# A change to a kernel

A Trainium2 kernel in raw Bass. Each change is traced through the code before it is run; then its result is given, and at the end why.

## The kernel

This version passes the check below. Parts that the changes do not touch are left out, as marked.

~~~python
from contextlib import ExitStack
import concourse.bass as bass
from concourse import mybir
ALU = mybir.AluOpType
ACT = mybir.ActivationFunctionType
F32 = mybir.dt.float32
F32R = mybir.dt.float32r
BF16 = mybir.dt.bfloat16
U32 = mybir.dt.uint32
AX = mybir.AxisListType
ds = bass.ds
P = 128
# ... lines 13 to 28 left out
):
    B, T, D = x.shape
    O = gate_up.shape[1]
    I = ctx_w.shape[2]
    E, _, DFF = w1.shape
    TOPK = 2
    TT = T // P
    KD = D // P
    KI = I // P
# ... lines 38 to 53 stand in the diff
            return stack.enter_context(nc.sbuf_tensor(name, shape, dt))
        def sem(name):
            return ctx.enter_context(nc.semaphore(name))
        def each(name):
            return [sem(f"{name}{b}") for b in range(B)]
        slot = [ctx.enter_context(nc.psum_tensor(f"slot{i}", [P, 2, 512], F32)) for i in range(4)]
# ... lines 60 to 70 stand in the diff
        SLOTS = [uses.split() for uses in SLOT_USES]
        ALL_DRAINED = [len(uses) for uses in SLOTS]
        def place(use):
            for i, uses in enumerate(SLOTS):
# ... lines 75 to 82 stand in the diff
        neg_half = sb("neg_half", [P, 4])
        half = sb("half", [P, 4])
        euler = sb("euler", [P, TOPK * NT])
        gwt_hi = sb("gwt_hi", [P, KD, E], F32R)
        gwt_lo = sb("gwt_lo", [P, KD, E], F32R)
# ... lines 88 to 95 left out
        lk = sb("lk", [P, TOPK, NT])
        lmax = sb("lmax", [P, NT])
        lsub = sb("lsub", [P, TOPK, NT])
        lexp = sb("lexp", [P, TOPK, NT])
# ... lines 100 to 116 stand in the diff
        var_e = [batch_sb(f"var_e{c}_", [P, TT]) for c in (1, 2)]
        rstd = [batch_sb(f"rstd{c}_", [P, TT]) for c in (1, 2)]
        nmean = [batch_sb(f"nmean{c}_", [P, TT]) for c in (1, 2)]
        nmr = [batch_sb(f"nmr{c}_", [P, TT]) for c in (1, 2)]
        peak = [batch_sb("peak_x", [P, 2, KD]), batch_sb("peak_a", [P, 2, KI])]
        clip = batch_sb("clip", [P, 2, KD])
        crec = batch_sb("crec", [P, KD])
        ratio = batch_sb("ratio", [P, KD])
        sroot = batch_sb("sroot", [P, KD])
        smooth = batch_sb("smooth", [P, 2, KD])
# ... lines 127 to 149 stand in the diff
        filled = [sem(f"filled{i}") for i in range(4)]
        drained = [sem(f"drained{i}") for i in range(4)]
        dve_link = sem("dve_link")
        pool_link = sem("pool_link")
        gwt_ps, gwt_ready = sem("gwt_ps"), sem("gwt_ready")
        var_ready, rstd_ready, nmr_ready = each("var_ready"), each("rstd_ready"), each("nmr_ready")
        xn_ready, xn2_ready = each("xn_ready"), each("xn2_ready")
        ratio_ready, root_ready, smooth_ready = each("ratio_ready"), each("root_ready"), each("smooth_ready")
        srow_ready, wmul_ready = each("srow_ready"), each("wmul_ready")
# ... lines 159 to 178 stand in the diff
            sp.dma_start(gw_rows, gate_w).then_inc(gw_load, 16)
            def load_x(b):
                sp.dma_start(res[:, b * TT:(b + 1) * TT, :], x_v[b]).then_inc(x_load[b], 16)
            def load_w(b):
                sp.dma_start(wv[b][:, :, :], wt_v[b]).then_inc(w_load[b], 16)
# ... lines 184 to 191 left out
            for b in range(B):
                sp.dma_start(cv[b][:, :, :], cx_v[b]).then_inc(c_load[b], 16)
            sp.wait_ge(top_ready, 1)
# ... lines 195 to 228 stand in the diff
            for j in range(TT):
                sp.wait_ge(y_free, before + (B - 1) * TT + j + 1)
                sp.dma_start(out_v[B - 1, :, j, :], res[:, (B - 1) * TT + j, :]).then_inc(stored, 16)
            sp.wait_ge(stored, 16 * (B - 1 + TT))
        @block.gpsimd
        def _(pool):
            g = nc.gpsimd
            g.memset(ident[:, :], 0.0).then_inc(pool_link, 1)
# ... lines 237 to 321 left out
            add_residual(2, 1)
            add_residual(3, 0)
# ... lines 324 to 332 stand in the diff
            pe.wait_ge(consts_ready, 1)
            pe.wait_ge(gw_load, 16)
            for k in range(KD):
                last = t.transpose(bank[7][:, k * E:(k + 1) * E], gw_rows[:, k * P:(k + 1) * P], ident[0:E, 0:E])
            last.then_inc(gwt_ps, 1)
            pe.wait_ge(gwt_ready, 1)
            def fill(use):
                i, n = place(use)
                if n:
                    pe.wait_ge(drained[i], n)
                return slot[i], filled[i]
            def emptied(use):
                i, n = place(use)
                pe.wait_ge(drained[i], n + 1)
            def raw_weight(b, h):
                pe.wait_ge(w_load[b], 16)
                ps, full = fill(f"w.{b}.{h}")
                for k in range(H):
                    for j in range(OT):
                        at = (H * h + k) * P
                        last = t.transpose(ps[:, k, j * P:(j + 1) * P], wv[b][:, j, at:at + P], ident[:, :])
                last.then_inc(full, 1)
            def raw_context(b):
# ... lines 356 to 360 left out
                last.then_inc(full, 1)
# ... lines 362 to 387 left out
            def rounded_w(b, c, h):
# ... lines 389 to 395 left out
                last.then_inc(full, 1)
            def scale_row(b, c):
# ... lines 398 to 401 left out
                last.then_inc(full, 1)
            def product(b, c, h):
# ... lines 404 to 408 left out
                for j in range(H):
                    at = (H * h + j) * P
                    for k in range(n):
                        last = t.matmul(ps[:, j, :], xq[b][:, k, at:at + P], wq[b][:, k, :],
                                        start=(k == 0), stop=(k == n - 1))
                last.then_inc(full, 1)
            def gated(b):
                ps, full = fill(f"a.{b}")
                for j in range(TT):
                    pe.wait_ge(a_ready[b], j + 1)
                    for k in range(KI):
                        last = t.transpose(ps[:, k, j * P:(j + 1) * P], xv[b][:, j, k * P:(k + 1) * P], ident[:, :])
                last.then_inc(full, 1)
            def normed2(b, h):
                ps, full = fill(f"y.{b}.{h}")
                for j in range(TT):
                    pe.wait_ge(xn2_ready[b], j + 1)
                    for k in range(H):
                        at = (H * h + k) * P
# ... lines 428 to 442 stand in the diff
                ps, full = fill("e")
                t.matmul(ps[:, 0, 0:E], logit_sum[:, 0:1].to_broadcast([E, P]), ident[0:E, 0:E],
                         start=True, stop=True).then_inc(full, 1)
            def logit_columns():
                for i in range(4):
                    pe.wait_ge(drained[i], ALL_DRAINED[i])
                for n in range(NT):
                    last = t.transpose(bank[3][:, n * E:(n + 1) * E],
                                       wsc_row[n // TT][0:E, n % TT * P:(n % TT + 1) * P], ident[0:E, 0:E])
                last.then_inc(logcol_ps, 1)
# ... lines 453 to 541 left out
            normed2(3, 1)
            router(2)
# ... lines 544 to 595 stand in the diff
            def normalise(b, c):
                act.wait_ge(nmr_ready[b], c)
                for j in range(TT):
                    s.activation(xv[b][:, j, :], res[:, b * TT + j, :], ACT.Identity, bias=nmr[c - 1][b][:, j:j + 1],
                                 scale=rstd[c - 1][b][:, j:j + 1]).then_inc(xn_ready[b] if c == 1 else xn2_ready[b], 1)
            sums = [0]
            def summed(ins):
                sums[0] += 1
                ins.then_inc(mom_link, 1)
                act.wait_ge(mom_link, sums[0])
            def moments(b, c):
                act.wait_ge(x_load[b], 16)
                for j in range(TT):
                    ins = s.activation(xv[b][:, j, :], res[:, b * TT + j, :], ACT.Identity,
# ... lines 610 to 612 left out
                for j in range(TT):
                    ins = s.activation(xv[b][:, j, :], res[:, b * TT + j, :], ACT.Square,
                                       bias=nmean[0][b][:, j:j + 1], accum_out=mv[b][:, j, 1:2])
# ... lines 616 to 618 left out
            def drain(use):
                i, n = place(use)
                act.wait_ge(filled[i], n + 1)
                return slot[i], drained[i]
            def keep_smooth_row(b, c):
                n = D if c == 1 else I
                ps, _ = drain(f"r{c}.{b}")
                s.copy(rows[b][:, 0:n], ps[:, 1, 0:n]).then_inc(srow_ready[b], 1)
            def round_x(b, c):
                n = D if c == 1 else I
                act.wait_ge(xscale_ready[b], c)
                for j in range(TT):
                    v = xv[b][:, j, 0:n]
                    s.activation(v, v, ACT.Copy, bias=ROUND, scale=rscale[b][:, 0, j:j + 1]).then_inc(xr_ready[b], 1)
            def integers_x(b, c, h):
                act.wait_ge(wmul_ready[b], OT * c)
                ps, empty = drain(f"xq{c}.{b}.{h}" if c == 1 else f"xq2.{b}")
                s.activation(xq[b][:, H * h:H * h + H, :], ps[:, :, :], ACT.Copy, bias=-ROUND).then_inc(empty, 1)
            def integers_w(b, c, h):
                ps, empty = drain(f"wq{c}.{b}.{h}" if c == 1 else f"wq2.{b}")
                s.activation(wq[b][:, H * h:H * h + H, :], ps[:, :, :], ACT.Copy, bias=-ROUND).then_inc(empty, 1)
            def keep_scale_row(b, c):
                ps, empty = drain(f"s{c}.{b}")
                s.copy(wsc_row[b][:, :], ps[:, 0, :]).then_inc(empty, 1)
            def gate(b, h):
                i, n = place(f"p1.{b}.{h}")
# ... lines 645 to 662 stand in the diff
            moments(1, 1)
            normalise(0, 1)
# ... lines 665 to 713 left out
            integers_x(1, 2, 0)
            gate(3, 1)
# ... lines 716 to 723 stand in the diff
            keep_scale_row(2, 2)
            keep_logits(0)
            round_x(3, 2)
            keep_scale_row(3, 2)
# ... lines 728 to 772 stand in the diff
            chain = [0]
            def link(ins):
                chain[0] += 1
                ins.then_inc(dve_link, 1)
                dve.wait_ge(dve_link, chain[0])
# ... lines 778 to 780 left out
            v.tensor_tensor(gwt_lo[:, :, :], g_ps, gwt_hi[:, :, :].bitcast(F32), ALU.subtract).then_inc(gwt_ready, 1)
            def drain(use):
                i, n = place(use)
                dve.wait_ge(filled[i], n + 1)
                return slot[i], drained[i]
            def emptied(use):
                i, n = place(use)
                dve.wait_ge(drained[i], n + 1)
            def moments(b, c):
# ... lines 790 to 800 left out
                v.tensor_scalar(var_e[c - 1][b][:, :], mv[b][:, :, 1], LN_EPS, None, ALU.add).then_inc(var_ready[b], 1)
# ... lines 802 to 837 left out
            def smooth_x(b, c):
                n = D if c == 1 else I
                dve.wait_ge(srow_ready[b], c)
                ps, empty = drain(f"r{c}.{b}")
                row = ps[:, 0:1, 0:n].to_broadcast([P, TT, n])
                m = xv[b][:, :, 0:n]
                v.tensor_tensor(m, m, row, ALU.mult).then_inc(empty, 1)
# ... lines 845 to 849 left out
            def dequant(b, c, h):
                emptied(f"s{c}.{b}")
                ps, empty = drain(f"p{c}.{b}.{h}")
                dst = xv[b] if c == 1 else wv[b]
                for j in range(H):
                    ins = v.scalar_tensor_tensor(out=dst[:, H * h + j, :], in0=ps[:, j, :],
                                                 scalar=scale[b][:, 0, H * h + j:H * h + j + 1], in1=wsc_row[b][:, :],
# ... lines 857 to 867 stand in the diff
                v.tensor_reduce(logit_sum[:, :], logit_part[:, :], AX.X, ALU.add).then_inc(sum_ready, 1)
                ps, empty = drain("e")
                v.tensor_copy(sum_row[:, :], ps[:, 0, 0:E]).then_inc(empty, 1)
# ... lines 871 to 873 left out
            def pick_logits():
# ... lines 875 to 880 left out
                for k in range(TOPK):
                    link(v.tensor_tensor(picked[:, :, :], cols,
                                         onehot[:, k:k + 1, :].to_broadcast([P, NT, E]), ALU.mult))
                    link(v.tensor_reduce(lk[:, k, :], picked[:, :, :], AX.X, ALU.add))
# ... lines 885 to 897 stand in the diff
            amax_w(1, 0)
# ... lines 899 to 972 left out
            keep_lo(2, 1)
# ... lines 974 to 1030 stand in the diff
def kernel(**inputs):
    import numpy as np
# ... lines 1033 to 1036 left out
    for name in _INS:
        a = np.ascontiguousarray(inputs[name])
        arrays[f"in_{name}"] = a
        args.append(nc.dram_tensor(f"in_{name}", a.shape, mybir.dt.from_np(a.dtype), kind="ExternalInput").ap())
    args.append(nc.dram_tensor("out_x", _OUT, F32, kind="ExternalOutput").ap())
# ... lines 1042 to 1044 left out
~~~

## The check

Each version is built for the chip and then run in the instruction-level simulator with its race detector on. The run must end, and the outputs must be finite and agree with the reference within bounds. A version can fail by a data race, a semaphore race, a deadlock, NaN or inf, wrong values, a read of memory that it has not written, or a refusal by the build. The simulator fills memory that was never written with NaN and refuses most reads of bytes that still belong to an earlier tile. The race detector takes semaphore waits and drains, with what follows from them, as order. Queue order serves between TensorE's matmuls and transposes, except in the row-tile case below; on another engine it does not order a compute instruction's write after an earlier compute instruction's read, whatever the distance. It also counts as data races, when nothing orders them, two engines on one PSUM bank and 32-partition quadrant, reads included; two matmuls from different row tiles of one tiling mode into one bank and quadrant; and two Pool instructions in which different Q7 cores both read or both write the same 16 partitions, the cores being counted from each operand's start partition. A wait on an engine's compute instruction covers its earlier compute instructions. Most reads of SBUF or PSUM bytes last written under another tensor's name are refused, padding included.

## Change 1, to the kernel above

~~~diff
--- before.py
+++ after.py
@@ -38,16 +38,17 @@
     OT = O // P
     H = KD // 2
     NT = B * TT
-    FT = 4
-    GROUPS = DFF // (FT * P)
-    PAIRS = TOPK * GROUPS // 2
+    FW = 2 * P
+    EP = DFF // FW
+    PAIRS = TOPK * EP
+    NU = PAIRS * 2
     assert O == 2 * I and T == 512 and D == 512 and OT == TT == KD == 4
     x_v = x.rearrange("b (p j) d -> b p j d", j=TT)
     out_v = out.rearrange("b (p j) d -> b p j d", j=TT)
     wt_v = gate_up.rearrange("b (j p) d -> b p j d", p=P)
     cx_v = ctx_w.rearrange("b (j p) i -> b p j i", p=P)
-    w1_v = w1.rearrange("e (k p) (u f) -> e u p k f", p=P, f=P)
-    w2_v = w2.rearrange("e (u f) d -> e u f d", f=P)
+    w1_v = w1.rearrange("e (k p) (u f) -> e u p k f", p=P, f=FW)
+    w2_v = w2.rearrange("e (u r f) d -> e u f r d", r=2, f=P)
     b1_v = b1.rearrange("e (u f) -> e u f", f=P)
     with ExitStack() as ctx:
         def sb(name, shape, dt=F32, stack=ctx):
@@ -60,11 +61,11 @@
         bank = [slot[i // 2][:, i % 2, :] for i in range(8)]
         SLOT_USES = (
             ("w.3.0 c.1 x.2.1 p1.0.1 wq1.1.0 x.3.1 a.0 r1.3 p1.2.1 s1.3 wq1.3.0 xq1.3.1 p1.3.0 wq2.1 c.3 a.3 xq2.2 "
-             "r2.3 s2.3 wq2.3 p2.3.0 y.1.1 y.2.1 r.2 "),
+             "r2.3 s2.3 wq2.3 p2.3.0 y.1.1 y.2.1 r.2 e "),
             ("w.2.0 w.3.1 x.2.0 xq1.0.0 wq1.0.0 x.3.0 wq1.1.1 xq1.2.0 xq1.2.1 wq1.2.1 c.2 wq1.3.1 xq2.1 p2.1.0 "
-             "y.0.0 wq2.2 r.0 p2.2.1 p2.3.1 y.1.0 y.2.0 "),
+             "y.0.0 wq2.2 r.0 p2.2.1 p2.3.1 y.1.0 y.2.0 r.3 "),
             ("w.0.1 w.1.0 x.0.1 x.1.1 w.2.1 s1.0 r1.1 xq1.1.0 xq1.1.1 s1.1 p1.1.0 wq1.2.0 s1.2 p1.2.0 xq2.0 s2.0 "
-             "p2.0.0 a.2 s2.1 p2.1.1 xq2.3 r.1 y.3.1 r.3 e "),
+             "p2.0.0 a.2 s2.1 p2.1.1 xq2.3 r.1 y.3.1 "),
             ("w.0.0 w.1.1 x.0.0 x.1.0 r1.0 c.0 xq1.0.1 wq1.0.1 p1.0.0 r1.2 p1.1.1 r2.0 xq1.3.0 a.1 wq2.0 r2.1 "
              "p2.0.1 p1.3.1 r2.2 y.0.1 s2.2 p2.2.0 y.3.0 "),
         )
@@ -75,8 +76,11 @@
                 if use in uses:
                     return i, uses.index(use)
         res = sb("res", [P, NT, D])
-        xt_hi = sb("xt_hi", [P, KD, B * T], F32R)
-        xt_lo = sb("xt_lo", [P, KD, B * T], F32R)
+        N_OP = 14
+        B11H, B11L, B21H, B21L, B22H, B22L, T1H, T1L, T3H, T3L, T2H, T2L, T4L, T4H = range(N_OP)
+        HI_AT = ((B11H, B21H), (T1L, B22H))
+        LO_AT = ((B11L, B21L), (T3L, B22L))
+        FULL_AT = ((T2H, T4H), (T1H, T3H))
         ident = sb("ident", [P, P])
         ones = sb("ones", [P, P])
         iota8 = sb("iota8", [P, E])
@@ -100,17 +104,18 @@
         lden = sb("lden", [P, NT])
         lrec = sb("lrec", [P, NT])
         rw = sb("rw", [P, PAIRS, NT])
-        b1_rows = sb("b1_rows", [TOPK * GROUPS * FT, P])
+        b1_rows = sb("b1_rows", [NU, P])
         gelu_warm = sb("gelu_warm", [P, 1])
-        b1_col = sb("b1_col", [P, TOPK * GROUPS * FT])
+        b1_col = sb("b1_col", [P, NU])
+        b1_now = sb("b1_now", [P, 2])
         early = ExitStack()
         def batch_sb(name, shape, dt=F32):
             return [sb(f"{name}{b}", shape, dt, early) for b in range(B)]
+        xf = [sb(f"xf{tp}", [P, N_OP, H * T], F32, early) for tp in range(2)]
+        def part(tp, i, n=1):
+            return xf[tp][:, i:i + n, :].rearrange("p o t -> p (o t)")
         wv = batch_sb("wv", [P, OT, D])
         cv = batch_sb("cv", [P, OT, I])
-        xq = batch_sb("xq", [P, KD, T], BF16)
-        xv = batch_sb("xv", [P, TT, D])
-        wq = batch_sb("wq", [P, KD, O], BF16)
         wsc_row = batch_sb("wsc_row", [P, O])
         stats = batch_sb("stats", [P, TT, 6])
         mv = batch_sb("mv", [P, TT, 2])
@@ -127,23 +132,40 @@
         rmax = batch_sb("rmax", [P, 2, TT])
         scale = batch_sb("scale", [P, 2, TT])
         rscale = batch_sb("rscale", [P, 2, TT])
-        rows = [xq[b][:, :, :].bitcast(F32).rearrange("p k t -> p (k t)") for b in range(B)]
         gw_rows = wsc_row[0][0:E, :]
+        XV_AT = ((B11H, 2), (B21H, 2), (B22H, 2), (T2L, 2))
+        XQ_AT = (T2H, T1H, T3H, T2L)
+        WQ_AT = (T4H, T1L, T3L, T4L)
+        xv = [part(1, i, n).rearrange("p (j d) -> p j d", j=TT) for i, n in XV_AT]
+        rows = [part(0, i) for i in XQ_AT]
+        xq = [part(0, i).bitcast(BF16).rearrange("p (k t) -> p k t", k=KD) for i in XQ_AT]
+        wq = [part(0, i).bitcast(BF16).rearrange("p (k o) -> p k o", k=KD) for i in WQ_AT]
         early.close()
-        raw1 = sb("raw1", [P, FT, KD, P])
-        raw2 = sb("raw2", [P, FT, D])
-        w1_hi, w1_lo, w2_hi, w2_lo = [], [], [], []
-        def weight_set(h):
-            w1_hi.append(sb(f"w1_hi{h}", [P, FT, KD, P], F32R))
-            w1_lo.append(sb(f"w1_lo{h}", [P, FT, KD, P], F32R))
-            w2_hi.append(sb(f"w2_hi{h}", [P, FT, D], F32R))
-            w2_lo.append(sb(f"w2_lo{h}", [P, FT, D], F32R))
-        weight_set(0)
-        hid = [sb(f"hid{h}", [P, T]) for h in range(2)]
-        h_hi = [sb(f"h_hi{h}", [P, T], F32R) for h in range(2)]
-        h_lo = [sb(f"h_lo{h}", [P, T], F32R) for h in range(2)]
+        xo = [sb(f"xo{tp}", [P, N_OP, H, T], F32R) for tp in range(2)]
+        def whole(tp, i):
+            return xo[tp][:, i, :, :].rearrange("p k t -> p (k t)")
+        raw1 = sb("raw1", [P, KD, FW])
+        raw2 = sb("raw2", [P, 2, D])
+        ssum = sb("ssum", [P, 4, H, P])
+        a_hi = sb("a_hi", [P, 7, H, P], F32R)
+        a_lo = sb("a_lo", [P, 7, H, P], F32R)
+        w2_hi = sb("w2_hi", [P, 2, D], F32R)
+        w2_lo = sb("w2_lo", [P, 2, D], F32R)
         b2_row = sb("b2_row", [P, TOPK, D])
-        weight_set(1)
+        h_hi = sb("h_hi", [P, 4, T], F32R)
+        h_lo = sb("h_lo", [P, 4, T], F32R)
+        e1 = sb("e1", [P, T])
+        e2 = sb("e2", [P, T])
+        e3 = sb("e3", [P, T])
+        hid11 = sb("hid11", [P, T])
+        hid = (hid11, e3, e1, e2)
+        def block_a(f, h):
+            return raw1[:, H * h:H * h + H, f * P:f * P + P]
+        A11, A12, A21, A22 = block_a(0, 0), block_a(0, 1), block_a(1, 0), block_a(1, 1)
+        S1, S2, S3, S4 = (ssum[:, i, :, :] for i in range(4))
+        A_OF = (A11, S2, A12, S3, S1, A22, S4)
+        T_ORDER = (1, 3, 4, 5)
+        B_OF = ((B11H, B11L), (T2H, T2L), (B21H, B21L), (T3H, T3L), (T1H, T1L), (T4H, T4L), (B22H, B22L))
         consts_ready = sem("consts_ready")
         x_load, w_load, c_load, gw_load = each("x_load"), each("w_load"), each("c_load"), sem("gw_load")
         mom_link = sem("mom_link")
@@ -159,20 +181,24 @@
         xscale_ready, wscale_ready = each("xscale_ready"), each("wscale_ready")
         xr_ready, wr_ready = each("xr_ready"), each("wr_ready")
         silu_ready, a_ready, res_added = each("silu_ready"), each("a_ready"), each("res_added")
-        hi_ready = each("hi_ready")
+        lo_ready = each("lo_ready")
+        tsum_ready = [sem(f"tsum_ready{tp}") for tp in range(2)]
+        thi_ready = [sem(f"thi_ready{tp}") for tp in range(2)]
+        t_ready = [sem(f"t_ready{tp}") for tp in range(2)]
         sum_ready, top_ready = sem("sum_ready"), sem("top_ready")
         logcol_ps, lsub_ready, lexp_ready = sem("logcol_ps"), sem("lsub_ready"), sem("lexp_ready")
-        raw1_load = [sem(f"raw1_load{s}") for s in range(FT)]
-        raw2_load = [sem(f"raw2_load{s}") for s in range(FT)]
+        raw1_load, raw2_load = sem("raw1_load"), sem("raw2_load")
         b1_load, b2_load = sem("b1_load"), sem("b2_load")
         b1_ps, b1_ready = sem("b1_ps"), sem("b1_ready")
-        raw_in = sem("raw_in")
-        w_hi_ready, w_ready = sem("w_hi_ready"), sem("w_ready")
-        up_ready, hid_ready, h_ready = sem("up_ready"), sem("hid_ready"), sem("h_ready")
+        raw1_in, raw2_in = sem("raw1_in"), sem("raw2_in")
+        sums_ready, a_hi_ready, a_ops_ready = sem("sums_ready"), sem("a_hi_ready"), sem("a_ops_ready")
+        w2_hi_ready, w2_ready, w2_free = sem("w2_hi_ready"), sem("w2_ready"), sem("w2_free")
+        prod_done, e1_ready, comb_ready = sem("prod_done"), sem("e1_ready"), sem("comb_ready")
+        hid_ready, h_ready = sem("hid_ready"), sem("h_ready")
         y_ready, y_free = sem("y_ready"), sem("y_free")
         stored = sem("stored")
-        up_bank, y_bank = bank[0:2], bank[4:8]
-        STEPS = FT * B
+        x_bank, p_bank, w_bank, y_bank = bank[0], bank[1], bank[2], bank[4:8]
+        b1_bank = bank[7][:, 0:NU]
         block = ctx.enter_context(nc.Block())
         @block.sync
         def _(sp):
@@ -195,34 +221,30 @@
             def value_of(k):
                 return sp.value_load(top_i[0:1, k:k + 1], min_val=0, max_val=E - 1)
             expert = [value_of(0)]
-            def load_unit(e, u, s):
-                sp.dma_start(raw1[:, s, :, :], w1_v[ds(e, 1), ds(u, 1)].rearrange("e u p k f -> (e u p) k f")
-                             ).then_inc(raw1_load[s], 16)
-                sp.dma_start(raw2[:, s, :], w2_v[ds(e, 1), ds(u, 1)].rearrange("e u f d -> (e u f) d")
-                             ).then_inc(raw2_load[s], 16)
-            for s in range(FT):
-                load_unit(expert[0], s, s)
-                if s == 1:
-                    expert.append(value_of(1))
-                    for k in range(TOPK):
-                        sp.dma_start(b1_rows[k * GROUPS * FT:(k + 1) * GROUPS * FT, :],
-                                     b1_v[ds(expert[k], 1)].rearrange("e u f -> (e u) f")).then_inc(b1_load, 16)
+            def load_w1(p):
+                sp.dma_start(raw1[:, :, :], w1_v[ds(expert[p // EP], 1), p % EP].rearrange("e p k f -> (e p) k f")
+                             ).then_inc(raw1_load, 16)
+            def load_w2(p):
+                sp.dma_start(raw2[:, :, :], w2_v[ds(expert[p // EP], 1), p % EP].rearrange("e f r d -> (e f) r d")
+                             ).then_inc(raw2_load, 16)
+            load_w1(0)
+            load_w2(0)
+            expert.append(value_of(1))
+            for k in range(TOPK):
+                sp.dma_start(b1_rows[2 * k * EP:2 * (k + 1) * EP, :],
+                             b1_v[ds(expert[k], 1)].rearrange("e u f -> (e u) f")).then_inc(b1_load, 16)
             for k in range(TOPK):
                 sp.dma_start(b2_row[:, k, :], b2[ds(expert[k], 1), :].to_broadcast([P, D])).then_inc(b2_load, 16)
-            for s in range(FT):
-                sp.wait_ge(raw1_load[s], 16)
-                sp.sem_inc(raw_in, 1)
-                sp.wait_ge(raw2_load[s], 16)
-                sp.sem_inc(raw_in, 1)
-            for g in range(1, TOPK * GROUPS):
-                for s in range(FT):
-                    sp.wait_ge(w_ready, 2 * ((g - 1) * FT + s) + 2)
-                    load_unit(expert[g // GROUPS], (g % GROUPS) * FT + s, s)
-                    sp.wait_ge(raw1_load[s], 16 * (g + 1))
-                    sp.sem_inc(raw_in, 1)
-                    sp.wait_ge(raw2_load[s], 16 * (g + 1))
-                    sp.sem_inc(raw_in, 1)
-            before = TT + (TOPK * GROUPS - 1) * NT
+            for p in range(1, PAIRS):
+                sp.wait_ge(a_ops_ready, 7 * p)
+                load_w1(p)
+                sp.wait_ge(w2_ready, 2 * p)
+                load_w2(p)
+                sp.wait_ge(raw1_load, 16 * (p + 1))
+                sp.sem_inc(raw1_in, 1)
+                sp.wait_ge(raw2_load, 16 * (p + 1))
+                sp.sem_inc(raw2_in, 1)
+            before = TT + (PAIRS - 1) * NT
             for b in range(B - 1):
                 sp.wait_ge(y_free, before + (b + 1) * TT)
                 sp.dma_start(out_v[b], res[:, b * TT:(b + 1) * TT, :]).then_inc(stored, 16)
@@ -324,9 +346,74 @@
             add_residual(3, 1)
             inv_std(2, 2)
             inv_std(3, 2)
+            def kept(b, h):
+                slot_i, n = place(f"y.{b}.{h}")
+                pool.wait_ge(drained[slot_i], n + 1)
+            def operand_sums(tp, router_use):
+                even, odd = 2 * tp, 2 * tp + 1
+                slot_i, n = place(router_use)
+                kept(even, 0)
+                kept(odd, 0)
+                pool.wait_ge(filled[slot_i], n + 1)
+                g.tensor_tensor(part(tp, T1L), part(tp, T1H), part(tp, T2H), ALU.subtract).then_inc(tsum_ready[tp], 1)
+                kept(odd, 1)
+                pool.wait_ge(tsum_ready[tp], 1)
+                g.tensor_tensor(part(tp, T2L), part(tp, T3H), part(tp, T1L), ALU.subtract).then_inc(tsum_ready[tp], 1)
+                g.tensor_tensor(part(tp, T3L), part(tp, T3H), part(tp, T1H), ALU.subtract).then_inc(tsum_ready[tp], 1)
+                kept(even, 1)
+                pool.wait_ge(tsum_ready[tp], 2)
+                g.tensor_tensor(part(tp, T4L), part(tp, T4H), part(tp, T2L), ALU.subtract).then_inc(tsum_ready[tp], 1)
+            operand_sums(0, "r.1")
             pool.wait_ge(lsub_ready, TOPK)
             g.tensor_tensor(lexp[:, :, :].rearrange("p k n -> p (k n)"), euler[:, :],
                             lsub[:, :, :].rearrange("p k n -> p (k n)"), ALU.pow).then_inc(lexp_ready, 1)
+            def hid_lo(p, tp, i):
+                pool.wait_ge(hid_ready, 8 + 8 * (2 * p + tp) + 2 * i + 2)
+                g.tensor_tensor(h_lo[:, i, :], hid[i][:, :], h_hi[:, i, :].bitcast(F32), ALU.subtract
+                                ).then_inc(h_ready, 1)
+            def weight_sums(p):
+                pool.wait_ge(raw1_in, p + 1)
+                g.tensor_tensor(S1, A21, A22, ALU.add).then_inc(sums_ready, 1)
+                pool.wait_ge(sums_ready, 4 * p + 5)
+                g.tensor_tensor(S2, S1, A11, ALU.subtract).then_inc(sums_ready, 1)
+                g.tensor_tensor(S3, A11, A21, ALU.subtract).then_inc(sums_ready, 1)
+                pool.wait_ge(sums_ready, 4 * p + 6)
+                g.tensor_tensor(S4, A12, S2, ALU.subtract).then_inc(sums_ready, 1)
+            def weight_lo(p, i):
+                pool.wait_ge(a_hi_ready, 7 * p + 7 + i + 1)
+                g.tensor_tensor(a_lo[:, i, :, :], A_OF[i], a_hi[:, i, :, :].bitcast(F32), ALU.subtract
+                                ).then_inc(a_ops_ready, 1)
+            def down_lo(p, n, f):
+                pool.wait_ge(w2_hi_ready, 2 * p + 2 + n + 1)
+                g.tensor_tensor(w2_lo[:, f, :], raw2[:, f, :], w2_hi[:, f, :].bitcast(F32), ALU.subtract
+                                ).then_inc(w2_ready, 1)
+            def pair(p, first, final):
+                for i in range(4):
+                    hid_lo(p, 0, i)
+                if first:
+                    operand_sums(1, "r.3")
+                if not final:
+                    weight_sums(p)
+                    weight_lo(p, 0)
+                hid_lo(p, 1, 0)
+                if not final:
+                    weight_lo(p, 1)
+                    weight_lo(p, 2)
+                hid_lo(p, 1, 1)
+                if not final:
+                    weight_lo(p, 3)
+                hid_lo(p, 1, 2)
+                hid_lo(p, 1, 3)
+                if not final:
+                    weight_lo(p, 4)
+                    weight_lo(p, 5)
+                    weight_lo(p, 6)
+                    down_lo(p, 0, 1)
+                    down_lo(p, 1, 0)
+            pair(0, True, False)
+            with pool.Fori(1, PAIRS - 1) as p:
+                pair(p, False, False)
+            pair(PAIRS - 1, False, True)
         @block.tensor
         def _(pe):
             t = nc.tensor
@@ -428,15 +515,16 @@
                         last = t.transpose(ps[:, k, j * P:(j + 1) * P], xv[b][:, j, at:at + P], ident[:, :])
                 last.then_inc(full, 1)
             def router(b):
-                emptied(f"y.{b}.0")
-                emptied(f"y.{b}.1")
                 ps, full = fill(f"r.{b}")
-                at, n = b * T, 0
-                for k in range(KD):
-                    for a, v in ((gwt_hi, xt_hi), (gwt_hi, xt_lo), (gwt_lo, xt_hi)):
-                        last = t.matmul(ps[0:E, 0, :], a[:, k, :], v[:, k, at:at + T],
-                                        start=(n == 0), stop=(n == 3 * KD - 1))
-                        n += 1
+                n = 0
+                for h in range(KD // H):
+                    pe.wait_ge(lo_ready[b], h + 1)
+                    hi, lo = HI_AT[b % 2][h], LO_AT[b % 2][h]
+                    for k in range(H):
+                        for a, v in ((gwt_hi, hi), (gwt_hi, lo), (gwt_lo, hi)):
+                            last = t.matmul(ps[0:E, 0, :], a[:, H * h + k, :], xo[b // 2][:, v, k, :],
+                                            start=(n == 0), stop=(n == 3 * KD - 1))
+                            n += 1
                 last.then_inc(full, 1)
             def expert_sums():
                 pe.wait_ge(sum_ready, 1)
@@ -544,52 +632,67 @@
             router(3)
             expert_sums()
             logit_columns()
-            def up(group, h, f, at):
-                pe.wait_ge(w_ready, 2 * (group * FT + f) + 1)
+            def strassen(p, tp, i, dst, start, first):
+                if tp == 0:
+                    pe.wait_ge(a_ops_ready, 7 * p + i + 1)
+                if first and i in T_ORDER:
+                    pe.wait_ge(t_ready[tp], T_ORDER.index(i) + 1)
+                hi, lo = B_OF[i]
                 n = 0
-                for k in range(KD):
-                    for a, v in ((w1_hi, xt_hi), (w1_hi, xt_lo), (w1_lo, xt_hi)):
-                        last = t.matmul(up_bank[f % 2][:, :], a[h][:, f, k, :], v[:, k, ds(at, T)],
-                                        start=(n == 0), stop=(n == 3 * KD - 1))
+                for k in range(H):
+                    for a, v in ((a_hi, hi), (a_hi, lo), (a_lo, hi)):
+                        last = t.matmul(dst, a[:, i, k, :], xo[tp][:, v, k, :], start=(start and n == 0),
+                                        stop=(n == 3 * H - 1), skip_group_check=True)
                         n += 1
-                last.then_inc(up_ready, 1)
-            def down(group, h, f, b):
-                pe.wait_ge(w_ready, 2 * (group * FT + f) + 2)
-                pe.wait_ge(h_ready, group * STEPS + b * FT + f + 1)
+                last.then_inc(prod_done, 1)
+            def down(p, tp, s, i, f, start):
+                q = 2 * p + tp
+                pe.wait_ge(h_ready, 4 + 4 * q + i + 1)
                 for j in range(TT):
-                    if f == 0:
-                        pe.wait_ge(y_free, group * NT + b * TT + j + 1)
+                    if start:
+                        pe.wait_ge(y_free, 8 * q + TT * s + j + 1)
                     n = 0
                     for a, v in ((h_hi, w2_hi), (h_hi, w2_lo), (h_lo, w2_hi)):
-                        last = t.matmul(y_bank[j][:, :], a[f % 2][:, j * P:(j + 1) * P], v[h][:, f, :],
-                                        start=(f == 0 and n == 0), stop=(f == FT - 1 and n == 2),
+                        last = t.matmul(y_bank[j][:, :], a[:, i, j * P:(j + 1) * P], v[:, f, :],
+                                        start=(start and n == 0), stop=(not start and n == 2),
                                         skip_group_check=True)
                         n += 1
-                    if f == FT - 1:
+                    if not start:
                         last.then_inc(y_ready, 1)
-            def pair_of_groups(p, final):
-                for h in range(2):
-                    group = 2 * p + h
-                    with pe.Fori(0, B - 1) as b:
-                        for f in range(FT):
-                            if f < FT - 1:
-                                up(group, h, f + 1, b * T)
-                            else:
-                                up(group, h, 0, b * T + T)
-                            down(group, h, f, b)
-                    for f in range(FT):
-                        if f < FT - 1:
-                            up(group, h, f + 1, (B - 1) * T)
-                        elif not (final and h):
-                            up(group + 1, 1 - h, 0, 0)
-                        down(group, h, f, B - 1)
-            up(0, 0, 0, 0)
+                return last
+            def pair(p, first, final):
+                for tp in range(2):
+                    q = 2 * p + tp
+                    pe.wait_ge(hid_ready, 8 * q + 2)
+                    strassen(p, tp, 0, x_bank, True, first)
+                    pe.wait_ge(comb_ready, 5 * q + 4)
+                    strassen(p, tp, 1, p_bank, True, first)
+                    pe.wait_ge(e1_ready, q + 1)
+                    strassen(p, tp, 2, x_bank, False, first)
+                    pe.wait_ge(comb_ready, 5 + 5 * q + 1)
+                    strassen(p, tp, 3, p_bank, False, first)
+                    pe.wait_ge(comb_ready, 5 * q + 5)
+                    strassen(p, tp, 4, w_bank, True, first)
+                    pe.wait_ge(comb_ready, 5 + 5 * q + 2)
+                    strassen(p, tp, 5, p_bank, False, first)
+                    pe.wait_ge(comb_ready, 5 + 5 * q + 3)
+                    strassen(p, tp, 6, w_bank, False, first)
+                    if first and tp == 0:
+                        pe.wait_ge(b1_ready, 1)
+                    if tp == 0:
+                        pe.wait_ge(w2_ready, 2 * p + 2)
+                    down(p, tp, 0, 0, 0, True)
+                    down(p, tp, 0, 2, 1, False)
+                    last = down(p, tp, 1, 1, 1, True)
+                    if tp == 1 and not final:
+                        last.then_inc(w2_free, 1)
+                    down(p, tp, 1, 3, 0, False)
             pe.wait_ge(b1_load, 16 * TOPK)
-            t.transpose(bank[2][:, 0:TOPK * GROUPS * FT], b1_rows[:, :],
-                        ident[0:TOPK * GROUPS * FT, 0:TOPK * GROUPS * FT]).then_inc(b1_ps, 1)
-            with pe.Fori(0, PAIRS - 1) as p:
-                pair_of_groups(p, False)
-            pair_of_groups(PAIRS - 1, True)
+            t.transpose(b1_bank, b1_rows[:, :], ident[0:NU, 0:NU]).then_inc(b1_ps, 1)
+            pair(0, True, False)
+            with pe.Fori(1, PAIRS - 1) as p:
+                pair(p, False, False)
+            pair(PAIRS - 1, False, True)
         @block.scalar
         def _(act):
             s = nc.scalar
@@ -645,18 +748,27 @@
                 act.wait_ge(drained[i], n + 1)
                 for j in range(H * h, H * h + H):
                     s.activation(xv[b][:, j, 0:I], xv[b][:, j, 0:I], ACT.Silu).then_inc(silu_ready[b], 1)
-            def keep_hi(b, h):
-                ps, _ = drain(f"y.{b}.{h}")
-                s.copy(xt_hi[:, H * h:H * h + H, b * T:b * T + T], ps[:, :, :]).then_inc(hi_ready[b], 1)
+            def keep_block(b, h):
+                ps, empty = drain(f"y.{b}.{h}")
+                s.copy(xo[b // 2][:, HI_AT[b % 2][h], :, :], ps[:, :, :])
+                s.copy(part(b // 2, FULL_AT[b % 2][h]), ps[:, :, :].rearrange("p k t -> p (k t)")).then_inc(empty, 1)
+            def operand_hi(tp, at, sums):
+                hi, lo = at
+                act.wait_ge(tsum_ready[tp], sums)
+                s.copy(whole(tp, hi), part(tp, lo)).then_inc(thi_ready[tp], 1)
+            def operands_hi(tp):
+                operand_hi(tp, (T2H, T2L), 2)
+                operand_hi(tp, (T3H, T3L), 3)
+                operand_hi(tp, (T1H, T1L), 3)
+                operand_hi(tp, (T4H, T4L), 4)
             def keep_logits(b):
                 ps, empty = drain(f"r.{b}")
                 s.activation(wsc_row[b][0:E, :], ps[0:E, 0, :], ACT.Copy, accum_out=logit_part[:, b:b + 1]
                              ).then_inc(empty, 1)
-            def split_hi(f):
-                act.wait_ge(raw1_load[f], 16)
-                s.copy(w1_hi[0][:, f], raw1[:, f]).then_inc(w_hi_ready, 1)
-                act.wait_ge(raw2_load[f], 16)
-                s.copy(w2_hi[0][:, f], raw2[:, f]).then_inc(w_hi_ready, 1)
+            def weight_hi(i):
+                s.copy(a_hi[:, i, :, :], A_OF[i]).then_inc(a_hi_ready, 1)
+            def down_hi(f):
+                s.copy(w2_hi[:, f, :], raw2[:, f, :]).then_inc(w2_hi_ready, 1)
             act.wait_ge(consts_ready, 1)
             s.preload_act_table(ACT.Silu)
             moments(0, 1)
@@ -716,8 +828,8 @@
             keep_smooth_row(2, 2)
             normalise(0, 2)
             round_x(2, 2)
-            keep_hi(0, 0)
-            keep_hi(0, 1)
+            keep_block(0, 0)
+            keep_block(0, 1)
             integers_x(2, 2, 0)
             integers_w(2, 2, 0)
             keep_smooth_row(3, 2)
@@ -728,45 +840,85 @@
             integers_x(3, 2, 0)
             integers_w(3, 2, 0)
             normalise(1, 2)
-            keep_hi(1, 0)
-            keep_hi(1, 1)
+            keep_block(1, 0)
+            keep_block(1, 1)
             normalise(2, 2)
             normalise(3, 2)
-            keep_hi(2, 0)
-            keep_hi(2, 1)
+            keep_block(2, 0)
+            keep_block(2, 1)
             keep_logits(1)
-            keep_hi(3, 0)
-            keep_hi(3, 1)
+            keep_block(3, 0)
+            keep_block(3, 1)
+            operand_hi(0, (T2H, T2L), 2)
             keep_logits(2)
+            operand_hi(0, (T3H, T3L), 3)
+            operand_hi(0, (T1H, T1L), 3)
+            operand_hi(0, (T4H, T4L), 4)
             keep_logits(3)
-            split_hi(0)
-            for f in range(1, FT):
-                split_hi(f)
             s.activation(gelu_warm[:, :], half[:, 0:1], ACT.Gelu_apprx_tanh)
+            act.wait_ge(raw1_load, 16)
+            weight_hi(0)
+            act.wait_ge(sums_ready, 2)
+            weight_hi(1)
+            weight_hi(2)
+            act.wait_ge(sums_ready, 4)
+            weight_hi(3)
+            weight_hi(4)
+            weight_hi(5)
+            weight_hi(6)
+            act.wait_ge(raw2_load, 16)
+            down_hi(1)
+            down_hi(0)
             act.wait_ge(b1_ps, 1)
-            s.copy(b1_col[:, :], bank[2][:, 0:TOPK * GROUPS * FT]).then_inc(b1_ready, 1)
+            s.copy(b1_col[:, :], b1_bank).then_inc(b1_ready, 1)
             act.wait_ge(b1_ready, 1)
-            def pair_of_groups(p, final):
-                for h in range(2):
-                    group = 2 * p + h
-                    with act.Fori(0, B) as b:
-                        for f in range(FT):
-                            act.wait_ge(up_ready, group * STEPS + b * FT + f + 1)
-                            col = group * FT + f
-                            bias = b1_col[:, ds(col, 1)]
-                            s.activation(hid[f % 2][:, :], up_bank[f % 2][:, :], ACT.Gelu_apprx_tanh,
-                                         bias=bias).then_inc(hid_ready, 1)
-                            s.activation(h_hi[f % 2][:, :], up_bank[f % 2][:, :], ACT.Gelu_apprx_tanh,
-                                         bias=bias).then_inc(hid_ready, 1)
-                            nxt = 1 - h
-                            if f == 2 and not (final and h):
-                                n = (group + 1) * FT + b
-                                act.wait_ge(raw_in, 2 * n + 2)
-                                s.copy(w1_hi[nxt][:, ds(b, 1)], raw1[:, ds(b, 1)]).then_inc(w_hi_ready, 1)
-                                s.copy(w2_hi[nxt][:, ds(b, 1)], raw2[:, ds(b, 1)]).then_inc(w_hi_ready, 1)
-            with act.Fori(0, PAIRS - 1) as p:
-                pair_of_groups(p, False)
-            pair_of_groups(PAIRS - 1, True)
+            def gelu(p, i, f, src):
+                bias = b1_now[:, f:f + 1]
+                s.activation(h_hi[:, i, :], src, ACT.Gelu_apprx_tanh, bias=bias).then_inc(hid_ready, 1)
+                s.activation(hid[i][:, :], src, ACT.Gelu_apprx_tanh, bias=bias).then_inc(hid_ready, 1)
+            def pair(p, first, final):
+                for tp in range(2):
+                    q = 2 * p + tp
+                    refill = tp == 1 and not final
+                    def next_hi(i):
+                        if refill:
+                            act.wait_ge(prod_done, 14 * p + 7 + i + 1)
+                            weight_hi(i)
+                    act.wait_ge(prod_done, 7 * q + 1)
+                    act.wait_ge(h_ready, 4 + 4 * q)
+                    s.copy(e1[:, :], x_bank).then_inc(e1_ready, 1)
+                    if tp == 0:
+                        s.copy(b1_now[:, :], b1_col[:, ds(2 * p, 2)]).then_inc(b1_ready, 1)
+                        act.wait_ge(b1_ready, p + 2)
+                    if refill:
+                        act.wait_ge(sums_ready, 4 * p + 8)
+                    next_hi(0)
+                    act.wait_ge(prod_done, 7 * q + 3)
+                    gelu(p, 0, 0, x_bank)
+                    next_hi(1)
+                    next_hi(2)
+                    act.wait_ge(comb_ready, 5 + 5 * q + 3)
+                    gelu(p, 1, 1, e3[:, :])
+                    next_hi(3)
+                    act.wait_ge(comb_ready, 5 + 5 * q + 4)
+                    gelu(p, 2, 1, e1[:, :])
+                    act.wait_ge(comb_ready, 5 + 5 * q + 5)
+                    gelu(p, 3, 0, e2[:, :])
+                    for i in (4, 5, 6):
+                        next_hi(i)
+                    if first and tp == 0:
+                        operands_hi(1)
+                    if refill:
+                        act.wait_ge(raw2_in, p + 1)
+                        act.wait_ge(w2_free, p + 1)
+                        down_hi(1)
+                        act.wait_ge(y_ready, 16 * p + 16)
+                        down_hi(0)
+            act.sem_inc(hid_ready, 8)
+            pair(0, True, False)
+            with act.Fori(1, PAIRS - 1) as p:
+                pair(p, False, False)
+            pair(PAIRS - 1, False, True)
         @block.vector
         def _(dve):
             v = nc.vector
@@ -857,11 +1009,16 @@
                                                  op0=ALU.mult, op1=ALU.mult)
                 ins.then_inc(empty, 1)
             def keep_lo(b, h):
-                ps, empty = drain(f"y.{b}.{h}")
-                dve.wait_ge(hi_ready[b], h + 1)
-                v.tensor_tensor(xt_lo[:, H * h:H * h + H, b * T:b * T + T], ps[:, :, :],
-                                xt_hi[:, H * h:H * h + H, b * T:b * T + T].bitcast(F32), ALU.subtract
-                                ).then_inc(empty, 1)
+                emptied(f"y.{b}.{h}")
+                tp, p = b // 2, b % 2
+                v.tensor_tensor(whole(tp, LO_AT[p][h]), part(tp, FULL_AT[p][h]),
+                                whole(tp, HI_AT[p][h]).bitcast(F32), ALU.subtract).then_inc(lo_ready[b], 1)
+            def operands_lo(tp):
+                dve.wait_ge(tsum_ready[tp], 4)
+                for n, (hi, lo) in enumerate(((T2H, T2L), (T3H, T3L), (T1H, T1L), (T4H, T4L))):
+                    dve.wait_ge(thi_ready[tp], n + 1)
+                    v.tensor_tensor(whole(tp, lo), part(tp, lo), whole(tp, hi).bitcast(F32), ALU.subtract
+                                    ).then_inc(t_ready[tp], 1)
             def choose_experts():
                 for b in range(B):
                     emptied(f"r.{b}")
@@ -885,13 +1042,27 @@
                 link(v.tensor_tensor(lmax[:, :], lk[:, 0, :], lk[:, 1, :], ALU.max))
                 for k in range(TOPK):
                     v.tensor_tensor(lsub[:, k, :], lk[:, k, :], lmax[:, :], ALU.subtract).then_inc(lsub_ready, 1)
-            def split_lo(f):
-                dve.wait_ge(w_hi_ready, 2 * f + 1)
-                v.tensor_tensor(w1_lo[0][:, f], raw1[:, f], w1_hi[0][:, f].bitcast(F32), ALU.subtract
-                                ).then_inc(w_ready, 1)
-                dve.wait_ge(w_hi_ready, 2 * f + 2)
-                v.tensor_tensor(w2_lo[0][:, f], raw2[:, f], w2_hi[0][:, f].bitcast(F32), ALU.subtract
-                                ).then_inc(w_ready, 1)
+            def weight_lo(i):
+                dve.wait_ge(a_hi_ready, i + 1)
+                v.tensor_tensor(a_lo[:, i, :, :], A_OF[i], a_hi[:, i, :, :].bitcast(F32), ALU.subtract
+                                ).then_inc(a_ops_ready, 1)
+            def weight_sum(n, dst, a, b, op):
+                v.tensor_tensor(dst, a, b, op).then_inc(sums_ready, 1)
+                dve.wait_ge(sums_ready, n)
+            def first_weights():
+                dve.wait_ge(raw1_load, 16)
+                weight_sum(1, S1, A21, A22, ALU.add)
+                weight_sum(2, S2, S1, A11, ALU.subtract)
+                weight_lo(0)
+                weight_sum(3, S3, A11, A21, ALU.subtract)
+                weight_sum(4, S4, A12, S2, ALU.subtract)
+                for i in range(1, 7):
+                    weight_lo(i)
+                dve.wait_ge(raw2_load, 16)
+                for n, f in enumerate((1, 0)):
+                    dve.wait_ge(w2_hi_ready, n + 1)
+                    v.tensor_tensor(w2_lo[:, f, :], raw2[:, f, :], w2_hi[:, f, :].bitcast(F32), ALU.subtract
+                                    ).then_inc(w2_ready, 1)
             dve.sem_inc(y_free, TT)
             amax_w(0, 0)
             amax_w(0, 1)
@@ -974,57 +1145,56 @@
             keep_lo(3, 0)
             keep_lo(3, 1)
             choose_experts()
+            operands_lo(0)
             pick_logits()
-            split_lo(0)
-            for f in range(1, FT):
-                split_lo(f)
+            first_weights()
             dve.wait_ge(lexp_ready, 1)
             link(v.tensor_tensor(lden[:, :], lexp[:, 0, :], lexp[:, 1, :], ALU.add))
             link(v.reciprocal(lrec[:, :], lden[:, :]))
             for p in range(PAIRS):
-                ins = v.tensor_tensor(rw[:, p, :], lexp[:, p * TOPK // PAIRS, :], lrec[:, :], ALU.mult)
+                ins = v.tensor_tensor(rw[:, p, :], lexp[:, p // EP, :], lrec[:, :], ALU.mult)
             link(ins)
-            def pair_of_groups(p, final):
-                for h in range(2):
-                    group = 2 * p + h
-                    last_group = final and h == 1
-                    with dve.Fori(0, B) as b:
-                        for f in range(FT):
-                            step = group * STEPS + b * FT + f
-                            dve.wait_ge(hid_ready, 2 * step + 2)
-                            v.tensor_tensor(h_lo[f % 2][:, :], hid[f % 2][:, :], h_hi[f % 2][:, :].bitcast(F32),
-                                            ALU.subtract).then_inc(h_ready, 1)
-                            nxt = 1 - h
-                            if f == 2 and not last_group:
-                                n = (group + 1) * FT + b
-                                dve.wait_ge(w_hi_ready, 2 * n + 2)
-                                v.tensor_tensor(w1_lo[nxt][:, ds(b, 1)], raw1[:, ds(b, 1)],
-                                                w1_hi[nxt][:, ds(b, 1)].bitcast(F32), ALU.subtract
-                                                ).then_inc(w_ready, 1)
-                                v.tensor_tensor(w2_lo[nxt][:, ds(b, 1)], raw2[:, ds(b, 1)],
-                                                w2_hi[nxt][:, ds(b, 1)].bitcast(F32), ALU.subtract
-                                                ).then_inc(w_ready, 1)
-                            if last_group and f < TOPK:
-                                for j in range(TT):
-                                    k = f
-                                    r = res[:, ds(b * TT + j, 1), :].rearrange("p o d -> p (o d)")
-                                    ins = v.scalar_tensor_tensor(
-                                        out=r, in0=b2_row[:, k, :], scalar=rw[:, k * (PAIRS // TOPK), ds(b * TT + j, 1)],
-                                        in1=r, op0=ALU.mult, op1=ALU.add)
-                                ins.then_inc(dve_link, 1)
-                                dve.wait_ge(dve_link, chain[0] + TOPK * b + f + 1)
+            dve.sem_inc(comb_ready, 5)
+            dve.sem_inc(h_ready, 4)
+            def pair(p, first, final):
+                for tp in range(2):
+                    q = 2 * p + tp
+                    def combine(dst, src, other):
+                        v.tensor_tensor(dst[:, :], src, other[:, :], ALU.add).then_inc(comb_ready, 1)
+                    dve.wait_ge(prod_done, 7 * q + 2)
+                    dve.wait_ge(e1_ready, q + 1)
+                    dve.wait_ge(h_ready, 4 + 4 * q)
+                    combine(e2, p_bank, e1)
+                    dve.wait_ge(prod_done, 7 * q + 4)
+                    combine(e3, p_bank, e1)
+                    dve.wait_ge(prod_done, 7 * q + 5)
+                    dve.wait_ge(comb_ready, 5 + 5 * q + 2)
+                    combine(e3, w_bank, e3)
+                    dve.wait_ge(prod_done, 7 * q + 6)
+                    combine(e1, p_bank, e1)
+                    dve.wait_ge(prod_done, 7 * q + 7)
+                    combine(e2, w_bank, e2)
+                    if tp == 1:
+                        dve.wait_ge(y_free, TT + NT * p + 2 * TT)
+                        for k in range(TOPK):
+                            r = res[:, ds(p, 1), :].rearrange("p o d -> p (o d)")
+                            weight = rw[:, k * EP, ds(p, 1)]
+                            v.scalar_tensor_tensor(out=r, in0=b2_row[:, k, :], scalar=weight, in1=r,
+                                                   op0=ALU.mult, op1=ALU.add).then_inc(dve_link, 1)
+                            dve.wait_ge(dve_link, chain[0] + TOPK * p + k + 1)
+                    for s in range(2):
                         for j in range(TT):
-                            dve.wait_ge(y_ready, group * NT + b * TT + j + 1)
-                            r = res[:, ds(b * TT + j, 1), :].rearrange("p o d -> p (o d)")
-                            ins = v.scalar_tensor_tensor(
-                                out=r, in0=y_bank[j][:, :], scalar=rw[:, p, ds(b * TT + j, 1)] if final else
-                                rw[:, ds(p, 1), ds(b * TT + j, 1)].rearrange("p a b -> p (a b)"),
-                                in1=r, op0=ALU.mult, op1=ALU.add)
-                            ins.then_inc(y_free, 1)
+                            n = (2 * tp + s) * TT + j
+                            dve.wait_ge(y_ready, NT * p + n + 1)
+                            r = res[:, n, :]
+                            v.scalar_tensor_tensor(out=r, in0=y_bank[j][:, :],
+                                                   scalar=rw[:, ds(p, 1), n:n + 1].rearrange("p a b -> p (a b)"),
+                                                   in1=r, op0=ALU.mult, op1=ALU.add).then_inc(y_free, 1)
             dve.wait_ge(b2_load, 16 * TOPK)
-            with dve.Fori(0, PAIRS - 1) as p:
-                pair_of_groups(p, False)
-            pair_of_groups(PAIRS - 1, True)
+            pair(0, True, False)
+            with dve.Fori(1, PAIRS - 1) as p:
+                pair(p, False, False)
+            pair(PAIRS - 1, False, True)
 LINKS = 44
 _INS = ["x", "fside_BxS2xS2_0", "ctx_1024", "L0_ffn_gate_w", "L0_ffn_w1", "L0_ffn_b1", "L0_ffn_w2", "L0_ffn_b2"]
 _OUT = (4, 512, 512)
~~~

### Trace

1. Hunks, in order.
   - Constants: FW=256, EP=DFF/256, PAIRS=2·EP, NU=2·PAIRS, plus new weight views.
   - SLOT_USES: `r.3` moves to slot 1 and `e` to slot 0.
   - SBUF: `xt_hi/xt_lo` become `xf`/`xo`, 14 operands per token pair `tp`. `xq`, `xv`, `wq` become views of `xf`. New `ssum`, `a_hi/a_lo`, `h_hi/h_lo`, `e1..e3`, `hid11`.
   - Semaphores: `lo_ready`, `tsum_ready`, `thi_ready`, `t_ready`, `prod_done`, `comb_ready` and others.
   - SP: one w1 and one w2 load per pair.
   - Pool: `operand_sums`, `weight_sums`, the low parts, a `pair` loop.
   - PE: `router` on `xo`, `strassen`, `down`, `pair`.
   - ACT: `keep_block`, `operand_hi`, `gelu`, `pair`.
   - DVE: `keep_lo`, `operands_lo`, `first_weights`, `pair`.

2. Shapes. The bias line `res[:, ds(p, 1), :]` covers all 16 token rows only if PAIRS=16, that is DFF=2048. DFF is not printed. With that value NU=32, so `b1_rows` has 32 partitions and fits.

3. Space. `xo` takes 2·14·1024·4 = 114688 bytes and `res` 32768. `raw1` through `hid11` add 63488, giving 210944 plus small tensors. The earlier layout at its early peak held `xt` 65536, `res` 32768 and 122880 of batch tensors, 221184 plus small ones, and was accepted. The new peak is smaller.

4. Algebra. Is the combination right? T1=B12−B11, T2=B22−T1, T3=B22−B12, and `T4L` = B21−T2 (sign flipped). Bank 0 gathers A11·B11 + A12·B21, which is C11. `e3` gets P1+P2+P4+P5, C22; `e1` gets P1+P2+P4+A22·(B21−T2), C21; `e2` gets P1+P2+P5+S4·B22, C12. `gelu` pairs them with f = 0, 1, 1, 0, and `down` with the matching i and f. The values agree.

5. Names over shared bytes. `xf` and `xo` overlay each other. `keep_block` writes the high part under `xo` and the full value under `xf`. `operand_sums` reads and writes only `part` (xf). `operand_hi` writes `whole(tp, hi)` from `part(tp, lo)`. `operands_lo` then rewrites `whole(tp, lo)`, turning each T*L into `xo` data. PE reads T*L through `xo`, so `operands_lo` must run for each `tp` before PE reads that operand.

6. Overlap with the views. `keep_block(1, 1)` writes T3H of tp 0, which is `xq[2]`. Slot 1 places `p2.3.1` before `y.1.0`, and ACT drains `y.1.0` first, so the products are finished by then. For tp 1, B11H/B11L is `xv[0]`, read by `normed2(0, ·)`, which precedes the batch-2 fills.

7. PSUM reuse. Banks 0 and 1 are slot 0, bank 2 is in slot 1, and banks 4 to 7 are slots 2 and 3. `logit_columns` waits `ALL_DRAINED` on all four slots before the new phase. The b1 transpose in bank 7 is covered by `pe.wait_ge(b1_ready, 1)` before `down`.

8. Counters at q=0. `hid_ready` begins at 8, `comb_ready` at 5 and `h_ready` at 4. PE needs 2, then 4, then `e1_ready` 1, then comb 6, 5, 7 and 8, all of which are produced. At q=1 the x-bank wait is `8 * q + 2` = 10, met by the first `gelu` of q=0. `y_free` for (q, s, j) needs 8q+4s+j+1, exactly the seed of 4 plus the previous use of bank j.

9. ACT in-place `gelu`. For i=1 the first activation reads `e3` into `h_hi`, and the second reads and writes `e3` with no wait between. Is the first read ordered before the second's write? No printed wait does it. The Trainium skill gives ScalarE as a strict FIFO queue with back-to-back ACTIVATEs overlapping, and the check does not count queue order here. This stays open as a possible race report at q=0.

10. Operand readiness, tp=0. PE executes `if first and i in T_ORDER: pe.wait_ge(t_ready[tp], T_ORDER.index(i) + 1)` in `pair(0, True, False)`. `t_ready[0]` is raised four times by `operands_lo(0)`, called after `choose_experts()`. Its inputs are ready: Pool runs `operand_sums(0, "r.1")`, giving `tsum_ready[0]`=4, and ACT issues four `operand_hi(0, ...)`.

11. Operand readiness, tp=1. Pool calls `operand_sums(1, "r.3")` under `if first`, so `tsum_ready[1]` reaches 4. ACT calls `operands_hi(1)` under `if first and tp == 0`, so `thi_ready[1]` reaches 4. DVE should then run `operands_lo(1)`. The DVE `pair(p, first, final)` body holds five combines, the b2 addition at tp=1, and the y accumulation. `first` is never used in it.

12. Could `operands_lo(1)` be elsewhere? The name is new, so any call must stand on an added line. The added DVE lines have the definition and `operands_lo(0)` only. The only increment of `t_ready` is `.then_inc(t_ready[tp], 1)` inside that function; Pool raises `tsum_ready` and ACT raises `thi_ready`. Hence `t_ready[1]` stays 0.

13. Following it. At p=0, tp=1, PE issues product 0, then for i=1 passes comb ≥ 9 and waits `t_ready[1] >= 1` for ever. `prod_done` stops at 8. DVE waits for 9 (`7 * q + 2`) in its first combine of q=1. ACT gets past `next_hi(0)` and waits for 10 at `7 * q + 3`. Pool waits for a `gelu` that never comes, and SP waits for more `a_ops_ready`. Nothing can free PE.

14. Remaining places. The final `y_free` waits of SP would count correctly if reached. `a_ops_ready`, `sums_ready` and `w2_ready` pass from DVE to Pool through waits on the earlier counts.

15. Weighing. The missing DVE step for the second token pair stops PE on every schedule, with a wait whose semaphore has no increment at all. The `gelu` write after read is met earlier in time, but depends on how the detector treats an in-place update on one engine. The forecast is a hang at the first pair's second half.

Verdict before the run: it deadlocks (chance of passing: 2 in 100).

### Result

The version deadlocked.

~~~text
DeadlockException: Deadlock detected!
simulate(): machine quiescent with 53 timeline(s) still parked — deadlock:
  core 0 I-1923: parked on SemWait { wait: SyncWait { sync_type: semaphore, id: 204, ant_name: Some("t_ready1"), wait_mode: sem_ge_imm, wait_value: Some(1), wait_reg: None }, receive_overhead_ns: 29 }
  core 0 I-2934: parked on SemWait { wait: SyncWait { sync_type: semaphore, id: 224, ant_name: Some("prod_done"), wait_mode: sem_ge_imm, wait_value: Some(10), wait_reg: None }, receive_overhead_ns: 8 }
~~~

## Trying a fix

Steps 11 to 13 found it: the message's t_ready1 wait for 1 is PE's, and prod_done at 10 is ACT's. A repair must call operands_lo(1) after the first half's combines, which Pool and ACT need first. The write after read of step 9 is ordered too.

~~~diff
--- before.py
+++ after.py
@@ -873,7 +873,9 @@
             s.copy(b1_col[:, :], b1_bank).then_inc(b1_ready, 1)
             act.wait_ge(b1_ready, 1)
-            def gelu(p, i, f, src):
+            def gelu(q, i, f, src):
                 bias = b1_now[:, f:f + 1]
                 s.activation(h_hi[:, i, :], src, ACT.Gelu_apprx_tanh, bias=bias).then_inc(hid_ready, 1)
+                if i:
+                    act.wait_ge(hid_ready, 8 * q + 2 * i + 9)
                 s.activation(hid[i][:, :], src, ACT.Gelu_apprx_tanh, bias=bias).then_inc(hid_ready, 1)
             def pair(p, first, final):
@@ -895,14 +897,14 @@
                     next_hi(0)
                     act.wait_ge(prod_done, 7 * q + 3)
-                    gelu(p, 0, 0, x_bank)
+                    gelu(q, 0, 0, x_bank)
                     next_hi(1)
                     next_hi(2)
                     act.wait_ge(comb_ready, 5 + 5 * q + 3)
-                    gelu(p, 1, 1, e3[:, :])
+                    gelu(q, 1, 1, e3[:, :])
                     next_hi(3)
                     act.wait_ge(comb_ready, 5 + 5 * q + 4)
-                    gelu(p, 2, 1, e1[:, :])
+                    gelu(q, 2, 1, e1[:, :])
                     act.wait_ge(comb_ready, 5 + 5 * q + 5)
-                    gelu(p, 3, 0, e2[:, :])
+                    gelu(q, 3, 0, e2[:, :])
                     for i in (4, 5, 6):
                         next_hi(i)
@@ -1175,4 +1177,6 @@
                     dve.wait_ge(prod_done, 7 * q + 7)
                     combine(e2, w_bank, e2)
+                    if first and tp == 0:
+                        operands_lo(1)
                     if tp == 1:
                         dve.wait_ge(y_free, TT + NT * p + 2 * TT)
~~~

All five combines of q=0 precede the new call, so Pool and ACT can bring tsum_ready1 and thi_ready1 to 4, and t_ready1 reaches 4 before PE needs more. Neither producer waits for the y accumulation, so no cycle arises. The added hid_ready wait counts 8q+2i+9, the seed of 8 plus every earlier gelu increment and the one just issued. The later pairs have never run and may hide another fault. Chance of passing: 86 in 100.

The patched version passed the check.

The run confirms that no wait is left unmet; the patched version was not run on a chip. The added call cures the fault. The new `hid_ready` wait, three times per `q`, orders more than the deadlock needs; its need is not proven. By the code the call could also stand after the y loops of `q` = 0, since PE's `down` there does not wait for `t_ready1`.

## Why change 1 failed

A wait for 1 or more on a semaphore that nothing increments cannot end: the rule comes from the code. The only increment of `t_ready` is inside `operands_lo`, one semaphore per token pair, and a call for one pair never serves the other. Before the change no such semaphore existed, and `keep_lo` wrote `xt_lo` for each batch. A chip would hang too: the Trainium skill's page on debugging hangs lists unsatisfiable semaphore waits as a cause.

The trace in hindsight. Steps 11 and 12 decided it. Recounted at the stop, beyond step 13: Pool needs `hid_ready` 18 and holds 16; SP needs `a_ops_ready` 14 and holds 8.

Step 9 left the in-place `gelu` open. The patched version puts a wait between its read and its write, so the pass does not show whether the check would report them without it, and it settles nothing about the chip. For the check, the pass settles space, values and the shared bytes of steps 3 to 6. Step 2 inferred DFF=2048, which is not printed, from the loop over `res`.

To carry over. For each semaphore in an array, list every index that is waited on, and find the calls that raise that same index to the count waited for.
